# A change to a kernel

A Trainium2 kernel in raw Bass. Each change is traced through the code before it is run; then its result is given, and at the end why.

## The inputs

The reference program's inputs, by name, type and shape:

~~~text
x: float32 [32, 256, 256]
cond_1024: float32 [32, 256]
ctx_1024: float32 [32, 256, 256]
L0_xcond_W_mod: float32 [256, 1536]
L0_xcond_b_mod: float32 [1536]
L0_xcond_W_qkv: float32 [256, 768]
L0_xcond_b_qkv: float32 [768]
L0_xcond_W_proj: float32 [256, 256]
L0_xcond_b_proj: float32 [256]
L0_xcond_W_qc: float32 [256, 256]
L0_xcond_b_qc: float32 [256]
L0_xcond_W_kvc: float32 [256, 512]
L0_xcond_b_kvc: float32 [512]
L0_xcond_W_cproj: float32 [256, 256]
L0_xcond_b_cproj: float32 [256]
L0_xcond_W_mlp1: float32 [256, 1024]
L0_xcond_b_mlp1: float32 [1024]
L0_xcond_W_mlp2: float32 [1024, 256]
L0_xcond_b_mlp2: float32 [256]
~~~

## The kernel

This version passes the check below. Parts that the changes do not touch are left out, as marked.

~~~python
from contextlib import ExitStack
import concourse.bass as bass
from concourse import mybir
F32 = mybir.dt.float32
F16 = mybir.dt.float16
ALU = mybir.AluOpType
ACT = mybir.ActivationFunctionType
AX_X = mybir.AxisListType.X
P = 128
LN_EPS = 1e-6
TILES = 16
SHIFT_UNIT = 64.0
# ... lines 13 to 35 left out
BANK = {
# ... lines 37 to 39 left out
AHEAD = {
# ... lines 41 to 54 left out
    31: {"max_cross": 2, "exp_cross": 8, "k": -1, "k_hi": -1, "r_back_self": 1, "qc_lo": 1, "normc": 4,
        "split_cross": 2, "m_cross": 3, "m_copy_cross": 4, "o_gather_cross": 7, "o_recip_cross": 8,
        "o_norm_cross": 2, "o_hi_cross": 2, "cproj": -4, "x3": -10, "ln3": -9, "norm3": -8, "t3": -8, "t3_hi": -8,
        "t3_lo": -8, "xm": -8, "mlp1_0": -8, "mlp1_1": -8, "mlp1_2": -8, "mlp1_3": -8, "gelu": -8, "g_hi_0": -4,
        "g_hi_1": -4, "g_hi_2": -2, "g_hi_3": -2, "g_lo_0": 2, "g_lo_1": 2, "g_lo_2": 2, "g_lo_3": 1, "mlp2_1": 1,
        "mlp2_2": 3, "mlp2_3": -4, "y": -2, "y_add": -2, "store": -1},
}
# ... lines 62 to 70 stand in the diff
    def __init__(self, n):
        self.n, self.pair, self.u = n, n // 2, n % 2
def moment(step, n):
    lag, half, slot = PLAN[step]
    return ((n + lag) * 2 + half) * TILES + slot - AHEAD.get(n, {}).get(step, 0)
# ... lines 76 to 100 left out
        for bank in set(BANK.values()):
# ... lines 102 to 105 left out
        self.last = max(max(at for _, at in self.steps), max(self.av))
def block_kernel(nc, x, cond, ctx_in, W_mod, b_mod, W_qkv, b_qkv, W_proj, b_proj, W_qc, b_qc, W_kvc, b_kvc,
                 W_cproj, b_cproj, W_mlp1, b_mlp1, W_mlp2, b_mlp2, out):
    NB, T, D = x.shape
    F = W_mlp1.shape[1]
    C, FC = D // P, F // P
    NH = 16
    HD = D // NH
    assert (NB, T, D, HD, C, FC) == (32, 256, 256, 16, 2, 8)
    PAIRS = NH // 2
    KINDS = ("self", "cross")
# ... lines 117 to 120 left out
    with ExitStack() as stack:
# ... lines 122 to 125 left out
        def sem(name):
            return stack.enter_context(nc.semaphore(name))
        def sems(name):
            return [sem(f"{name}_{u}") for u in range(2)]
        max_ps, exp_ps, o_ps, dense_ps = psum("max_ps", 2), psum("exp_ps", 2), psum("o_ps", 1), psum("dense_ps", 3)
# ... lines 131 to 134 left out
        w_hi = {n: sb(f"{n}_hi", [P, *s], F16) for n, s in w_shapes.items()}
        w_lo = {n: sb(f"{n}_lo", [P, *s], F16) for n, s in w_shapes.items()}
        ident = sb("ident", [P, P])
        ident16 = sb("ident16", [P, P], F16)
# ... lines 139 to 141 left out
        cols_a_all = sb("cols_a_all", [P, NB, 6])
# ... lines 143 to 149 left out
        X3 = sb("X3", [P, 2, D])
        Y = sb("Y", [P, 2, D])
# ... lines 152 to 160 left out
        rows_b = sb("rows_b", [P, 2, 2, D])
# ... lines 162 to 164 left out
        V = {k: sb(f"V_{k}", [P, 2, 2, NH, 2 * HD]) for k in KINDS}
# ... lines 166 to 170 left out
        o_sb = {k: sb(f"o_sb_{k}", [P, 2, C * T]) for k in KINDS}
        o_n = {k: sb(f"o_n_{k}", [P, C, T]) for k in KINDS}
        o_d = {k: sb(f"o_d_{k}", [P, 32]) for k in KINDS}
        o_r = {k: sb(f"o_r_{k}", [P, 32]) for k in KINDS}
        o_rb = {k: sb(f"o_rb_{k}", [P, C, T]) for k in KINDS}
        ot = {k: sb(f"ot_{k}", [P, 2, C, T], F16) for k in KINDS}
        G = sb("G", [P, FC, T])
        g_split = sb("g_split", [P, 2, FC, T], F16)
# ... lines 179 to 183 left out
        ready = {n: sem(f"ready_{n}") for n in BANK}
        taken = {n: sem(f"taken_{n}") for n in BANK}
        max_ready = {k: sem(f"max_ready_{k}") for k in KINDS}
        max_taken = {k: sem(f"max_taken_{k}") for k in KINDS}
        exp_ready = {k: sem(f"exp_ready_{k}") for k in KINDS}
        exp_taken = {k: sem(f"exp_taken_{k}") for k in KINDS}
        av_done = {k: sem(f"av_done_{k}") for k in KINDS}
        mh_step = {k: sem(f"mh_step_{k}") for k in KINDS}
        o_copied = {k: sem(f"o_copied_{k}") for k in KINDS}
        o_recip = {k: sem(f"o_recip_{k}") for k in KINDS}
        o_mult = {k: sem(f"o_mult_{k}") for k in KINDS}
        ot_hi, ot_lo = ({k: sem(f"{n}_{k}") for k in KINDS} for n in ("ot_hi", "ot_lo"))
        stats_done, mv_done = ({k: sem(f"{n}_{k}") for k in LN} for n in ("stats", "mv"))
        norm_step = {k: sem(f"norm_step_{k}") for k in LN}
# ... lines 198 to 204 stand in the diff
        mrow_in = {k: sems(f"mrow_{k}") for k in KINDS}
        o_n_in, o_d_in, r_out, o_rb_in = (
            {k: sems(f"{n}_{k}") for k in KINDS} for n in ("o_n_in", "o_d_in", "r_out", "o_rb_in"))
        bias_in, cond_in, late_in = sem("bias_in"), sem("cond_in"), sem("late_in")
        mod_in, mod_rest_in, b_mod_in = sem("mod_in"), sem("mod_rest_in"), sem("b_mod_in")
        w_in = [sem(f"w_in_{i}") for i in range(4)]
        w_hi_done, w_lo_done, mlp2_lo_done = sem("w_hi_done"), sem("w_lo_done"), sem("mlp2_lo_done")
# ... lines 212 to 223 stand in the diff
        def dmas(b, n):
            return (b.pair + 1) * (16 * n)
        def wait_dmas_before(eng, pair_of_sems, b, n):
            if b.n == 0:
                return
            eng.wait_ge(pair_of_sems[1 - b.u], dmas(Batch(b.n - 1), n))
# ... lines 230 to 234 left out
        stage = {"qkv": flat(probs)[:, 0:C * 3 * D], "proj": flat(probs)[:, C * 3 * D:C * 4 * D], "mlp1": flat(G),
                 "kvc": flat(o_sb["self"]), "qc": flat(o_n["self"]), "cproj": flat(o_n["cross"]),
                 "mlp2": g_split[:].rearrange("p s f t -> p (s f t)").bitcast(F32)}
        staged = {n: t.rearrange("p (k n) -> p k n", k=w_shapes[n][0]) for n, t in stage.items()}
        W_ORDER = ("qkv", "mlp1", "kvc", "proj", "qc", "cproj", "mlp2")
        w_wait = {"qkv": (0, 16), "mlp1": (1, 16), "kvc": (2, 64), "proj": (2, 64), "qc": (2, 64), "cproj": (2, 64),
                  "mlp2": (3, 16)}
# ... lines 242 to 248 stand in the diff
        PLAIN_COLS = {"qkv": slice(2 * D, 3 * D), "qc": None, "kvc": slice(D, 2 * D)}
        def w_parts(name, w):
            parts = []
# ... lines 252 to 262 left out
        MOD = room[0:NB, 0:6 * D]
        b_mod_rows = flat(probs)[0:NB, C * 4 * D:C * 4 * D + 6 * D]
        room2 = k_stack["cross"][:].rearrange("p u a b -> p (u a b)").bitcast(F32)
        cnd, cexp, cden, crec = (room2[0:NB, i * D:(i + 1) * D] for i in range(4))
        csil, v_bias = room2[0:NB, 4 * D:5 * D], room2[0:NB, 5 * D:6 * D]
        wm = V["self"][:].rearrange("p u t h d -> p (u t h d)")
        wm2 = V["cross"][:].rearrange("p u t h d -> p (u t h d)")
# ... lines 270 to 272 left out
        cT = sb("cT", [P, C, NB])
        shT = sb("shT", [P, 2, 4, NB], F16)
# ... lines 275 to 277 left out
        b_qk_col = sb("b_qk_col", [P, 2 * C])
        b_m1_col = sb("b_m1_col", [P, FC])
        b_kvc_col = sb("b_kvc_col", [P, 2 * C])
        def three(eng, dst, a_hi, a_lo, b_hi, b_lo, first=True, last=True):
            eng.matmul(dst, a_hi, b_hi, start=first, stop=False)
            eng.matmul(dst, a_hi, b_lo, start=False, stop=False)
            return eng.matmul(dst, a_lo, b_hi, start=False, stop=last)
# ... lines 285 to 287 left out
        def _(sp):
# ... lines 289 to 322 left out
            def sp_wait(s, value):
                if value > 0:
                    sp.wait_ge(s, value)
# ... lines 326 to 339 left out
            def do_stack(b, n):
# ... lines 341 to 346 left out
                for sign, parts in ((1, (1, 2) if n[0] == "q" else (0, 1)), (0, (0,) if n[0] == "q" else (2,))):
                    sp_wait(hi_done[n] if sign else taken[n], b.n + 1)
                    stack_of = (q_stack if n[0] == "q" else k_stack)[kind]
                    for part in parts:
                        for ab in range(2):
                            at = 64 * ab + HD * part
                            nc.sync.dma_start(stack_of[at:at + HD, b.u], split[n][64 * ab:64 * ab + 64, sign]
                                              ).then_inc(stacked[n][b.u], 16)
            def mrow(b, kind):
                sp_wait(taken[f"m_{kind}"], b.n + 1)
# ... lines 357 to 362 stand in the diff
                    sp.wait_ge(w_lo_done, w_turn("qc" if kind == "self" else "cproj"))
                sp_wait(o_copied[kind], b.n * 4 + 4)
                nc.sync.dma_start(o_d[kind][:], o_sb[kind][1:P:32].rearrange("p g (a e) -> p (g a) e", e=32)
                                  ).then_inc(o_d_in[kind][b.u], 16)
                sp_wait(ot_lo[kind], b.n)
                for g in range(2):
                    nc.sync.dma_start(o_n[kind][64 * g:64 * g + 64], o_sb[kind][0:P:2, g]
                                      ).then_inc(o_n_in[kind][b.u], 16)
# ... lines 371 to 374 left out
            def r_fetch(b, kind):
                sp_wait(r_out[kind][b.u], dmas(b, 1))
                sp_wait(o_mult[kind], b.n)
                for g in range(2):
                    rows = r_dram[kind][b.u, :, g]
                    (j_step, j_n), (e_step, e_n) = [tuple(v) for v in rows.ap]
                    nc.sync.dma_start(o_rb[kind][64 * g:64 * g + 64],
# ... lines 382 to 387 stand in the diff
            def at(slot, due):
                if due("rows_out"):
                    rows_out()
# ... lines 391 to 405 left out
                for n in split:
                    if (b := due(f"stack_{n}")):
# ... lines 408 to 448 stand in the diff
                    for c in range(C):
                        mm = pe.matmul(exp_ps[0:NB, i], cT[:, c], (wm, wm2)[c][:, (i + 1) * 2 * D:(i + 2) * 2 * D],
                                       start=c == 0, stop=c == C - 1)
                mm.then_inc(pe_set, 1)
            def mod_turn():
                pe.wait_ge(dve_set, dve_value["mod_add"])
                for i in range(2 * C):
                    mm = pe.transpose(o_ps[:, 0, i * NB:(i + 1) * NB], MOD[:, 3 * D + i * P:3 * D + (i + 1) * P],
                                      ident[0:NB, 0:NB])
                mm.then_inc(pe_set, 1)
            def shift():
# ... lines 460 to 476 left out
            def row_c():
# ... lines 478 to 480 left out
                for c in range(C):
                    mm = three(pe, exp_ps[0:NB, 1, 0:D], vcT[:, 0, c], vcT[:, 1, c], w_hi["cproj"][:, c],
                               w_lo["cproj"][:, c], c == 0, c == C - 1)
                mm.then_inc(pe_set, 1)
            def gate():
                pe.wait_ge(dve_set, dve_value["row_v_out"])
                pe.wait_ge(w_lo_done, w_turn("proj"))
                for c in range(C):
                    mm = three(pe, o_ps[0:NB, 0, D:2 * D], vbT[:, 0, c], vbT[:, 1, c], w_hi["proj"][:, c],
                               w_lo["proj"][:, c], c == 0, c == C - 1)
                mm.then_inc(pe_set, 1)
            def tenant(b, unit):
                if (prev := line.tenant_before.get((unit, b.n))):
                    pe.wait_ge(taken[prev[0]], prev[1] + 1)
                return dense_ps[:, BANK[unit]]
            def turn(b, unit, k):
# ... lines 497 to 503 stand in the diff
                mm.then_inc(ready[unit], 1)
            def features_out(b, unit, src, name, col):
                if b.n == 0:
                    pe.wait_ge(w_lo_done, w_turn(name))
                ps = tenant(b, unit)
                for m in range(2):
                    for c in range(C):
                        w = slice(col + m * P, col + (m + 1) * P)
                        mm = three(pe, ps[:, m * T:(m + 1) * T], w_hi[name][:, c, w], w_lo[name][:, c, w],
                                   src[:, 0, c], src[:, 1, c], c == 0, c == C - 1)
                mm.then_inc(ready[unit], 1)
            def tokens_out(b, unit, src, name, col):
                if b.n == 0:
                    pe.wait_ge(w_lo_done, w_turn(name))
                ps = tenant(b, unit)
                for t in range(2):
                    tok = slice(t * P, (t + 1) * P)
                    for c in range(C):
                        mm = three(pe, ps[:, t * D:(t + 1) * D], src[:, 0, c, tok], src[:, 1, c, tok],
                                   w_hi[name][:, c, col:col + D], w_lo[name][:, c, col:col + D], c == 0, c == C - 1)
                mm.then_inc(ready[unit], 1)
            def turn_maxima(b, kind):
                pe.wait_ge(mh_step[kind], b.n * 2 + 2)
                ps = tenant(b, f"m_{kind}")
                for qt in range(2):
                    mm = pe.transpose(ps[:, 0:P].bitcast(F16)[:, qt * P:(qt + 1) * P],
                                      mh_wide[kind][:, 32 * qt:32 * qt + P], ident16[:])
                mm.then_inc(ready[f"m_{kind}"], 1)
            def mlp2_part(b, part):
                t, half = part // 2, part % 2
# ... lines 534 to 546 stand in the diff
                p = t // 2
                if t == 0:
                    for n in (("q", "k") if kind == "self" else ("qc", "kc")):
                        pe.wait_ge(stacked[n][b.u], dmas(b, STACK_DMAS[n]))
                    if kind == "self" and b.n == 0:
                        pe.wait_ge(dve_set, 3)
# ... lines 553 to 556 left out
                for qt in range(2):
                    for ab in range(2):
                        rows = slice(64 * ab, 64 * ab + PART)
                        mm = pe.matmul(max_ps[:, ab, qt * T:(qt + 1) * T], q_stack[kind][rows, b.u, p, qt * P:(qt + 1) * P],
# ... lines 561 to 580 left out
            def values(kind, b, g):
# ... lines 582 to 588 left out
                elif (prev := line.exp_before.get((kind, b.n))):
                    pe.wait_ge(o_copied[prev[0]], prev[1] * 4 + 4)
                for kt in range(2):
                    for j in range(4):
                        tile = 4 * g + j
                        mm = pe.matmul(o_ps[32 * j:32 * j + 32, 0, (g % 2) * T:(g % 2 + 1) * T],
                                       V[kind][:, b.u, kt, 4 * g + j], probs[:, tile % 8, kt * T:(kt + 1) * T],
                                       start=kt == 0, stop=kt == 1, tile_position=(0, 32 * j),
# ... lines 597 to 602 stand in the diff
                    mod_turn()
                if due("shift"):
                    shift()
                if due("row_v"):
                    row_v()
                if due("row_c"):
                    row_c()
# ... lines 610 to 658 left out
        def _(act):
            def split_weight(name):
                s, value = w_wait[name]
                act.wait_ge(w_in[s], value)
                for src, dst, scale in w_parts(name, w_hi[name]):
                    last = nc.scalar.activation(dst, src, ACT.Copy, scale=scale)
                last.then_inc(w_hi_done, 1)
            act.wait_ge(cond_in, 16)
            nc.scalar.activation(cexp, cnd, ACT.Exp, scale=-1.0).then_inc(act_set, 1)
            for n in range(2):
                for a in range(2):
# ... lines 670 to 676 stand in the diff
                wait_count(act, ready[reader], b.n)
                if scales is None:
                    last = nc.scalar.activation(xt[k][:, 0].rearrange("p c t -> p (c t)"), bank(unit), ACT.Copy)
                else:
                    for c in range(C):
                        last = nc.scalar.activation(xt[k][:, 0, c], bank(unit)[:, c * T:(c + 1) * T], ACT.Copy,
                                                    scale=scales[c])
                last.then_inc(hi_done[unit], 1)
            def bank(unit):
                return dense_ps[:, BANK[unit]]
# ... lines 687 to 693 left out
            def keep_values(b, unit, kind):
# ... lines 695 to 698 left out
                nc.scalar.activation(V[kind][:, b.u].rearrange("p t h (e n) -> p (t h) e n", n=2)[:, :, :, 0],
                                     bank(unit).rearrange("p (h e) -> p h e", e=HD), ACT.Copy).then_inc(taken[unit], 1)
            def gelu_hi(b, i):
                act.wait_ge(taken[f"mlp1_{i}"], b.n + 1)
                if i == 0:
                    if b.n == 0:
                        act.wait_ge(mlp2_lo_done, 1)
# ... lines 706 to 712 stand in the diff
                    kind, b, t = e
                    if t % 4 == 0:
                        if t >= 8:
                            act.wait_ge(av_done[kind], b.n * 4 + t // 4 - 1)
                        elif (prev := line.exp_before.get((kind, b.n))):
# ... lines 718 to 722 left out
                if (v := line.av.get(slot)):
                    kind, b, g = v
                    act.wait_ge(av_done[kind], b.n * 4 + g + 1)
                    if g == 0:
                        if kind == "self" and b.n == 0:
                            act.wait_ge(w_lo_done, w_turn("kvc"))
                        wait_dmas_before(act, o_d_in[kind], b, 1)
                        wait_dmas_before(act, o_n_in[kind], b, 2)
# ... lines 731 to 737 stand in the diff
                if (b := due("tc_hi")):
                    turn_hi(b, "tc", "c", None)
                if (b := due("kc_hi")):
                    if b.n == 0:
                        act.wait_ge(dve_set, dve_value["columns"])
# ... lines 743 to 749 left out
                if (b := due("gelu")):
                    nc.scalar.activation(gelu_primer[:], neg_half[:, 0:1], ACT.Gelu_apprx_tanh)
                    wait_count(act, g_lo, b.n * 4)
                    for i in range(4):
                        act.wait_ge(ready[f"mlp1_{i}"], b.n + 1)
                        for m in range(2):
                            f = 2 * i + m
                            last = nc.scalar.activation(G[:, f], bank(f"mlp1_{i}")[:, m * T:(m + 1) * T],
# ... lines 758 to 770 stand in the diff
                if (b := due("v_hi")):
                    keep_values(b, "v", "self")
                if (b := due("t2_hi")):
# ... lines 774 to 778 left out
        def _(dve):
# ... lines 780 to 784 left out
            def then(ins):
                links[0] += 1
                ins.then_inc(chain, 1)
                dve.wait_ge(chain, links[0])
            then(nc.vector.tensor_scalar_add(cden, cexp, 1.0))
            then(nc.vector.reciprocal(crec, cden))
            nc.vector.tensor_tensor(csil, cnd, crec, ALU.mult).then_inc(dve_set, 1)
            dve.wait_ge(pe_set, 1)
            nc.vector.tensor_copy(cT[:].rearrange("p c b -> p (c b)"), dense_ps[:, 0, 0:C * NB]).then_inc(dve_set, 1)
            def split_weight(name):
                dve.wait_ge(w_hi_done, w_turn(name))
                for (src, dst, scale), (_, hi, _) in zip(w_parts(name, w_lo[name]), w_parts(name, w_hi[name])):
# ... lines 797 to 818 stand in the diff
                    part = slice((i + 1) * 2 * D, (i + 2) * 2 * D)
                    last = nc.vector.tensor_tensor(MOD[:, part], exp_ps[0:NB, i], b_mod_rows[:, part], ALU.add)
                last.then_inc(dve_set, 1)
            def shift_split():
                dve.wait_ge(pe_set, pe_value["mod_turn"])
                turned = o_ps[:, 0, 0:4 * NB].rearrange("p (i c b) -> p i c b", i=2, c=C)
                nc.vector.tensor_copy(shT[:, 0, 2:4], turned[:, 0]).then_inc(dve_set, 1)
# ... lines 826 to 829 left out
            def columns():
# ... lines 831 to 855 left out
                nc.vector.tensor_tensor(bc_row, exp_ps[0:NB, 1, 0:D], b_rows["cproj"], ALU.add)
                nc.vector.tensor_tensor(gb_m, MOD[:, 5 * D:6 * D], b_rows["mlp2"], ALU.mult).then_inc(dve_set, 1)
# ... lines 858 to 861 left out
            def bank(unit):
                return dense_ps[:, BANK[unit]]
# ... lines 864 to 883 left out
            def project_lo(b, n, biases):
                dve.wait_ge(hi_done[n], b.n + 1)
                for c in range(C):
                    last = nc.vector.scalar_tensor_tensor(out=split[n][:, 0, c], in0=bank(n)[:, c * T:(c + 1) * T],
# ... lines 888 to 890 left out
            def split_maxima(b, kind):
                wait_count(dve, ready[f"m_{kind}"], b.n)
                dve.wait_ge(max_taken[kind], (b.n + 1) * TILES)
                view = mh[kind].rearrange("p q a s r -> p (q a) s r")
                top = mx[kind][:].rearrange("p q a r -> p (q a) r")
                nc.vector.tensor_scalar_mul(view[:, :, 0], top, -1.0 / SHIFT_UNIT).then_inc(mh_step[kind], 1)
                dve.wait_ge(mh_step[kind], b.n * 2 + 1)
# ... lines 898 to 906 stand in the diff
                    shift_split()
                if due("columns"):
                    columns()
                if due("shift_out"):
                    shift_out()
                if due("row_v_out"):
                    row_v_out()
# ... lines 914 to 925 left out
                if (m := line.max.get(slot)):
                    kind, b, t = m
                    dve.wait_ge(max_ready[kind], b.n * TILES + t + 2)
                    nc.vector.tensor_reduce(mx[kind][:, :, :, t // 2].rearrange("p q a -> p a q"),
                                            max_ps[:].rearrange("p a (q k) -> p a q k", q=2), AX_X, ALU.max
                                            ).then_inc(max_taken[kind], 2)
                if (b := due("ln1")):
# ... lines 933 to 943 stand in the diff
                if (b := due("x3")):
                    dve.wait_ge(ready["cproj"], b.n + 1)
                    dve.wait_ge(xc_done, b.n + 1)
                    wait_count(dve, y_done, b.n)
                    nc.vector.tensor_tensor(X3[:].rearrange("p t d -> p (t d)"), bank("cproj"),
                                            XC[:, b.u].rearrange("p t d -> p (t d)"), ALU.add).then_inc(taken["cproj"], 1)
# ... lines 950 to 958 left out
                if (b := due("x2")):
# ... lines 960 to 962 left out
                    nc.vector.tensor_tensor(X2[:, b.u], bank("proj").rearrange("p (t d) -> p t d", t=2),
                                            rows_a[:, b.u, 0:1].to_broadcast([P, 2, D]), ALU.mult).then_inc(taken["proj"], 1)
                if (b := due("ln2")):
                    dve.wait_ge(x2_done, b.n + 1)
                    statistics(b, "2", X2[:, b.u])
                if (b := due("t1_lo")):
                    turn_lo(b, "t1", "1", [cols_a_all[:, b.n, 4 + c:5 + c] for c in range(C)])
                if (b := due("q_lo")):
# ... lines 971 to 982 stand in the diff
                    project_lo(b, "qc", [cols_c[:, c:c + 1] for c in range(C)])
                if (b := due("lnc")):
                    dve.wait_ge(c_in[b.u], dmas(b, 1))
# ... lines 986 to 988 left out
        def _(pool):
            nc.gpsimd.memset(ident[:], 0.0).then_inc(ident_zero, 1)
            pool.wait_ge(ident_zero, 1)
# ... lines 992 to 998 stand in the diff
            def v_ones_set():
                pool.wait_ge(pe_set, pe_value["mod_rest"])
                for kind in KINDS:
                    last = nc.gpsimd.memset(V[kind][:], 1.0)
                last.then_inc(v_ones, 1)
            def lo_mlp2():
                pool.wait_ge(w_hi_done, len(W_ORDER))
                nc.gpsimd.tensor_tensor(w_lo["mlp2"][:], staged["mlp2"], w_hi["mlp2"][:], ALU.subtract
                                        ).then_inc(mlp2_lo_done, 1)
# ... lines 1008 to 1010 left out
            def normalise(b, k, src):
# ... lines 1012 to 1019 left out
                for t in range(2):
                    last = nc.gpsimd.tensor_scalar(xn[k][:, t], src[:, t], nm[k][:, t:t + 1], rs[k][:, t:t + 1],
                                                   ALU.add, ALU.mult)
                last.then_inc(norm_step[k], 1)
            def at(slot, due):
                if due("v_ones"):
                    v_ones_set()
                if due("lo_mlp2"):
                    lo_mlp2()
# ... lines 1029 to 1035 stand in the diff
                if (b := due("norm1")):
                    normalise(b, "1", X[:, b.u])
                if (b := due("xr")):
                    pool.wait_ge(rows_a_in[b.u], dmas(b, 1))
                    wait_count(pool, x2_done, b.n)
                    nc.gpsimd.tensor_tensor(XR[:], X[:, b.u], rows_a[:, b.u, 1:2].to_broadcast([P, 2, D]), ALU.add
# ... lines 1042 to 1052 left out
                if (b := due("xm")):
                    pool.wait_ge(taken["cproj"], b.n + 1)
                    pool.wait_ge(rows_b_in[b.u], dmas(b, 1))
                    pool.wait_ge(norm_step["3"], b.n * 3 + 3)
                    nc.gpsimd.tensor_tensor(X3[:], X3[:], rows_b[:, b.u, 1:2].to_broadcast([P, 2, D]), ALU.add
# ... lines 1058 to 1069 stand in the diff
                if (b := due("norm2")):
                    normalise(b, "2", X2[:, b.u])
                if (b := due("normc")):
# ... lines 1073 to 1090 left out
~~~

## The check

Each version is built for the chip and then run in the instruction-level simulator with its race detector on. The run must end, and the outputs must be finite and agree with the reference within bounds. A version can fail by a data race, a semaphore race, a deadlock, NaN or inf, wrong values, a read of memory that it has not written, or a refusal by the build. The simulator fills memory that was never written with NaN and refuses most reads of bytes that still belong to an earlier tile.

## Change 1, to the kernel above

~~~diff
--- before.py
+++ after.py
@@ -62,9 +62,10 @@
 PE_ORDER = ("m_self", "m_cross", "qc", "cproj", "tc", "kc", "t3", "mlp1_0", "mlp1_1", "mlp1_2", "mlp1_3", "vc", "t1",
             "proj", "mlp2", "q", "k", "v", "t2")
 AV_AFTER = 6
-FOLD = {"hi_mlp1": -25, "hi_kvc": -13, "hi_proj": -12, "hi_qc": -12, "hi_cproj": -12, "hi_mlp2": -4,
+FOLD = {"mod_0": -43, "mod_0_out": -43, "mod_0_turn": -42, "mod_0_split": -42, "hi_qkv": -44, "lo_qkv": -41,
+        "q_bias": -30, "q_bias_out": -30, "hi_mlp1": -25, "hi_kvc": -13, "hi_proj": -12, "hi_qc": -12, "hi_cproj": -12, "hi_mlp2": -4,
         "lo_mlp1": -10, "lo_kvc": -9, "lo_proj": -8, "lo_qc": -8, "lo_cproj": -7, "lo_mlp2": 1,
-        "mod_rest": -29, "mod_add": -29, "mod_turn": -25, "shift_split": -23, "columns": -9,
+        "mod_rest": -41, "mod_add": -29, "mod_turn": -25, "shift_split": -23, "columns": -9,
         "shift": -4, "shift_out": -4, "row_v": -3, "row_v_out": -2, "row_c": -3, "row_c_out": -2, "gate": -1, "gate_out": -1,
         "rows_out": 0, "row_back": 1, "k_ones": 33, "v_ones": -25}
 class Batch:
@@ -198,7 +199,7 @@
         hi_done = {n: sem(f"hi_{n}") for n in ("t1", "t2", "tc", "t3", "q", "k", "qc", "kc")}
         g_hi, g_lo = sem("g_hi"), sem("g_lo")
         xr_done, xc_done, xm_done = sem("xr_done"), sem("xc_done"), sem("xm_done")
-        x2_done, y_done = sem("x2_done"), sem("y_done")
+        x2_done, y_done, half_ready = sem("x2_done"), sem("y_done"), sem("half_ready")
         x_in, c_in, stored = sems("x_in"), sems("c_in"), sems("stored")
         rows_a_in, rows_b_in = sems("rows_a_in"), sems("rows_b_in")
         stacked = {n: sems(f"stacked_{n}") for n in split}
@@ -212,12 +213,13 @@
         zeroed, ident_zero, ident_made, v_ones = sem("zeroed"), sem("ident_zero"), sem("ident_made"), sem("v_ones")
         k_ones, rows_stored, bc_in = sem("k_ones"), sem("rows_stored"), sem("bc_in")
         pe_set, dve_set, act_set = sem("pe_set"), sem("dve_set"), sem("act_set")
-        pe_value = {n: i for i, n in enumerate(("mod_rest", "mod_turn", "shift", "row_v", "row_c", "gate"), 5)}
+        pe_value = {n: i for i, n in enumerate(("mod_0", "mod_0_turn", "mod_rest", "q_bias", "mod_turn", "shift", "row_v", "row_c", "gate"), 2)}
         dve_value = {n: i for i, n in enumerate((
-            "mod_add", "shift_hi", "shift_split", "columns", "v_bias", "shift_out", "row_v_hi", "row_v_out", "row_c_out",
-            "gate_out"), 7)}
+            "mod_0_out", "shift_0_hi", "mod_0_split", "q_bias_out", "mod_add", "shift_hi", "shift_split", "columns", "v_bias", "shift_out", "row_v_hi", "row_v_out", "row_c_out",
+            "gate_out"), 3)}
         for order in (tuple(pe_value), tuple(n for n in dve_value if n in FOLD)):
             assert [FOLD[n] for n in order] == sorted(FOLD[n] for n in order)
+        LAST = NB - 1
         QKV_OF = {"q": "self", "k": "self", "qc": "cross", "kc": "cross"}
         STACK_DMAS = {"q": 6, "k": 6, "qc": 6, "kc": 6}
         PART = 3 * HD
@@ -242,7 +244,7 @@
         def w_turn(name):
             return W_ORDER.index(name) + 1
         for part in ("hi", "lo"):
-            order = [FOLD[f"{part}_{n}"] for n in W_ORDER[1:]]
+            order = [FOLD[f"{part}_{n}"] for n in W_ORDER]
             assert order[:-1] == sorted(order[:-1])
         assert FOLD["hi_mlp2"] >= FOLD["hi_cproj"]
         STACKED_COLS = {"qkv": [(0, HD ** -0.5), (D, 1.0)], "qc": [(0, HD ** -0.5)], "kvc": [(0, 1.0)]}
@@ -357,6 +359,16 @@
                 for ab in range(2):
                     nc.sync.dma_start(q_stack[kind][64 * ab + PART:64 * ab + PART + 2, b.u],
                                       mt[kind][16 * ab:16 * ab + 16]).then_inc(mrow_in[kind][b.u], 16)
+            def o_gather_last(b, kind):
+                sp_wait(ot_lo[kind], b.n)
+                sp_wait(o_mult[kind], b.n)
+                for c in range(C):
+                    sp_wait(o_copied[kind], b.n * 4 + 2 * c + 2)
+                    for g in range(2):
+                        nc.sync.dma_start(o_rb[kind][64 * g:64 * g + 64, c], o_sb[kind][1:P:2, g, c * T:(c + 1) * T]
+                                          ).then_inc((o_d_in, o_n_in)[c][kind][b.u], 16)
+                        nc.sync.dma_start(o_n[kind][64 * g:64 * g + 64, c], o_sb[kind][0:P:2, g, c * T:(c + 1) * T]
+                                          ).then_inc((o_d_in, o_n_in)[c][kind][b.u], 16)
             def o_gather(b, kind):
                 sp_wait(o_recip[kind], b.n)
                 if b.n == 0:
@@ -382,6 +394,12 @@
                                       bass.AP(tensor=rows.tensor, offset=rows.offset,
                                               ap=[[j_step, j_n], [0, HD], [e_step, e_n]])).then_inc(o_rb_in[kind][b.u], 16)
             def store(b):
+                if b.n == LAST:
+                    for t in range(2):
+                        sp_wait(y_done, b.n + 1 + t)
+                        nc.sync.dma_start(out[b.n:b.n + 1, t * P:(t + 1) * P].rearrange("a p d -> p (a d)"), Y[:, t]
+                                          ).then_inc(stored[b.u], 16)
+                    return
                 sp_wait(y_done, b.n + 1)
                 nc.sync.dma_start(out[b.n:b.n + 1].rearrange("a (t p) d -> p (a t) d", p=P), Y[:]
                                   ).then_inc(stored[b.u], 16)
@@ -408,41 +426,48 @@
                         do_stack(b, n)
                 for kind in KINDS:
                     if (b := due(f"o_gather_{kind}")):
-                        o_gather(b, kind)
-                    if (b := due(f"r_out_{kind}")):
+                        (o_gather_last if kind == "cross" and b.n == LAST else o_gather)(b, kind)
+                    if (b := due(f"r_out_{kind}")) and not (kind == "cross" and b.n == LAST):
                         r_store(b, kind)
-                    if (b := due(f"r_back_{kind}")):
+                    if (b := due(f"r_back_{kind}")) and not (kind == "cross" and b.n == LAST):
                         r_fetch(b, kind)
                 if (b := due("store")):
                     store(b)
             slots(at)
             for u in range(2):
-                sp.wait_ge(stored[u], 16 * NB // 2)
+                sp.wait_ge(stored[u], 16 * NB // 2 + 16 * (u == LAST % 2))
         @block.tensor
         def _(pe):
-            pe.wait_ge(ident_made, 1)
+            def fill(bank, count):
+                for _ in range(count):
+                    pe.matmul(bank[:, 0:P], ident16[:], ident16[:], start=True, stop=True)
+            pe.wait_ge(ident_made, 2)
+            fill(o_ps[:, 0], 36)
             pe.wait_ge(dve_set, 1)
             for c in range(C):
                 mm = pe.transpose(dense_ps[:, 0, c * NB:(c + 1) * NB], csil[:, c * P:(c + 1) * P], ident[0:NB, 0:NB])
             mm.then_inc(pe_set, 1)
-            pe.wait_ge(dve_set, 2)
-            pe.wait_ge(mod_in, 16 * 2)
-            for c in range(C):
-                mm = pe.matmul(max_ps[0:NB, 0], cT[:, c], (wm, wm2)[c][:, 0:2 * D], start=c == 0, stop=c == C - 1)
-            mm.then_inc(pe_set, 1)
-            pe.wait_ge(dve_set, 3)
-            for i in range(2 * C):
-                mm = pe.transpose(dense_ps[:, 1, i * NB:(i + 1) * NB], MOD[:, i * P:(i + 1) * P], ident[0:NB, 0:NB])
-            mm.then_inc(pe_set, 1)
-            pe.wait_ge(dve_set, 5)
-            pe.wait_ge(w_lo_done, w_turn("qkv"))
             sh = lambda part, lo, c: shT[:, lo, 2 * part + c]
-            for m in range(2 * C):
+            def mod_0():
+                pe.wait_ge(dve_set, 2)
+                pe.wait_ge(mod_in, 16 * 2)
                 for c in range(C):
-                    w = slice(m * P, (m + 1) * P)
-                    mm = three(pe, dense_ps[:, 0, m * NB:(m + 1) * NB], w_hi["qkv"][:, c, w], w_lo["qkv"][:, c, w],
-                               sh(0, 0, c), sh(0, 1, c), c == 0, c == C - 1)
-            mm.then_inc(pe_set, 1)
+                    mm = pe.matmul(max_ps[0:NB, 0], cT[:, c], (wm, wm2)[c][:, 0:2 * D], start=c == 0, stop=c == C - 1)
+                mm.then_inc(pe_set, 1)
+            def mod_0_turn():
+                pe.wait_ge(dve_set, 3)
+                for i in range(2 * C):
+                    mm = pe.transpose(dense_ps[:, 1, i * NB:(i + 1) * NB], MOD[:, i * P:(i + 1) * P], ident[0:NB, 0:NB])
+                mm.then_inc(pe_set, 1)
+            def q_bias():
+                pe.wait_ge(dve_set, 5)
+                pe.wait_ge(w_lo_done, w_turn("qkv"))
+                for m in range(2 * C):
+                    for c in range(C):
+                        w = slice(m * P, (m + 1) * P)
+                        mm = three(pe, dense_ps[:, 0, m * NB:(m + 1) * NB], w_hi["qkv"][:, c, w], w_lo["qkv"][:, c, w],
+                                   sh(0, 0, c), sh(0, 1, c), c == 0, c == C - 1)
+                mm.then_inc(pe_set, 1)
             def mod_rest():
                 pe.wait_ge(mod_rest_in, 16 * 2)
                 for i in range(2):
@@ -497,7 +522,7 @@
                 pe.wait_ge(norm_step[k], b.n * 3 + 3)
                 ps = tenant(b, unit)
                 if unit == "t1" and b.n == 0:
-                    pe.wait_ge(dve_set, 6)
+                    pe.wait_ge(dve_set, 5)
                 for c in range(C):
                     for t in range(2):
                         mm = pe.transpose(ps[:, c * T + t * P:c * T + (t + 1) * P], xn[k][:, t, c * P:(c + 1) * P], ident[:])
@@ -534,13 +559,20 @@
                 if part == 0:
                     if b.n == 0:
                         pe.wait_ge(mlp2_lo_done, 1)
+                    pe.wait_ge(g_lo, b.n * 4 + 2)
+                    tenant(b, "mlp2")
+                if part == 1:
                     pe.wait_ge(g_lo, b.n * 4 + 4)
-                    tenant(b, "mlp2")
                 ps = dense_ps[:, BANK["mlp2"]]
+                if part >= 2 and b.n == LAST:
+                    pe.wait_ge(max_taken["cross"], NB * TILES)
+                    ps = max_ps[:, 0]
                 tok = slice(t * P, (t + 1) * P)
                 for f in range(half * FC // 2, (half + 1) * FC // 2):
                     mm = three(pe, ps[:, t * D:(t + 1) * D], g_split[:, 0, f, tok], g_split[:, 1, f, tok],
                                w_hi["mlp2"][:, f], w_lo["mlp2"][:, f], f == 0, f == FC - 1)
+                if part == 1 and b.n == LAST:
+                    mm.then_inc(half_ready, 1)
                 if part == 3:
                     mm.then_inc(ready["mlp2"], 1)
             def maxima(kind, b, t):
@@ -597,6 +629,12 @@
                                        skip_group_check=True)
                 mm.then_inc(av_done[kind], 1)
             def at(slot, due):
+                if due("mod_0"):
+                    mod_0()
+                if due("mod_0_turn"):
+                    mod_0_turn()
+                if due("q_bias"):
+                    q_bias()
                 if due("mod_rest"):
                     mod_rest()
                 if due("mod_turn"):
@@ -670,7 +708,6 @@
                     for c in range(C):
                         nc.scalar.dma_start(b_qk_col[64 * a:64 * a + 64, n * C + c:n * C + c + 1], stacked_bias(b_qkv, n * D, a, c)
                                             ).then_inc(bias_in, 16)
-            split_weight("qkv")
             def turn_hi(b, unit, k, scales):
                 act.wait_ge(ready[unit], b.n + 1)
                 reader = {"1": "v", "2": "qc", "c": "vc", "3": "mlp1_3"}[k]
@@ -706,7 +743,7 @@
                     wait_count(act, ready["mlp2"], b.n)
                 nc.scalar.activation(g_split[:, 0, 2 * i:2 * i + 2], G[:, 2 * i:2 * i + 2], ACT.Copy).then_inc(g_hi, 1)
             def at(slot, due):
-                for name in W_ORDER[1:]:
+                for name in W_ORDER:
                     if due(f"hi_{name}"):
                         split_weight(name)
                 if (e := line.exp.get(slot)):
@@ -731,7 +768,7 @@
                     cols = slice((g % 2) * T, (g % 2 + 1) * T)
                     nc.scalar.activation(o_sb[kind][:, g % 2, (g // 2) * T:(g // 2 + 1) * T], o_ps[:, 0, cols], ACT.Copy).then_inc(o_copied[kind], 1)
                 for kind in KINDS:
-                    if (b := due(f"o_hi_{kind}")):
+                    if (b := due(f"o_hi_{kind}")) and not (kind == "cross" and b.n == LAST):
                         act.wait_ge(o_mult[kind], b.n + 1)
                         wait_count(act, ready["proj" if kind == "self" else "cproj"], b.n)
                         nc.scalar.activation(ot[kind][:, 0], o_n[kind][:], ACT.Copy).then_inc(ot_hi[kind], 1)
@@ -758,13 +795,15 @@
                                                         ACT.Gelu_apprx_tanh, bias=cols_b_all[:, b.n, C + f:C + f + 1])
                         last.then_inc(taken[f"mlp1_{i}"], 1)
                 for i in range(4):
-                    if (b := due(f"g_hi_{i}")):
+                    if (b := due(f"g_hi_{i}")) and b.n < LAST - 1:
                         gelu_hi(b, i)
                 if (b := due("t1_hi")):
                     if b.n == 0:
-                        act.wait_ge(dve_set, 6)
+                        act.wait_ge(dve_set, 5)
                     turn_hi(b, "t1", "1", [cols_a_all[:, b.n, 4 + c:5 + c] for c in range(C)])
                 if (b := due("q_hi")):
+                    if b.n == 0:
+                        act.wait_ge(dve_set, 6)
                     project_hi(b, "q", [cols_a_all[:, b.n, c:c + 1] for c in range(C)])
                 if (b := due("k_hi")):
                     project_hi(b, "k", [cols_a_all[:, b.n, C + c:C + c + 1] for c in range(C)])
@@ -797,22 +836,25 @@
                     last = nc.vector.scalar_tensor_tensor(out=dst, in0=src, scalar=scale, in1=hi,
                                                           op0=ALU.mult, op1=ALU.subtract)
                 last.then_inc(w_lo_done, 1)
-            dve.wait_ge(pe_set, 2)
-            dve.wait_ge(b_mod_in, 16)
-            nc.vector.tensor_tensor(MOD[:, 0:2 * D], max_ps[0:NB, 0], b_mod_rows[:, 0:2 * D], ALU.add).then_inc(dve_set, 1)
-            dve.wait_ge(pe_set, 3)
-            turned = dense_ps[:, 1, 0:4 * NB].rearrange("p (i c b) -> p i c b", i=2, c=C)
-            nc.vector.tensor_copy(shT[:, 0, 0:2], turned[:, 0]).then_inc(dve_set, 1)
-            dve.wait_ge(dve_set, 4)
-            nc.vector.tensor_tensor(shT[:, 1, 0:2], turned[:, 0], shT[:, 0, 0:2], ALU.subtract).then_inc(dve_set, 1)
-            nc.vector.tensor_scalar_add(cols_a_all[:, :, 4:6].rearrange("p b c -> p c b"), turned[:, 1], 1.0)
-            split_weight("qkv")
-            dve.wait_ge(bias_in, 16 * 8)
-            then(nc.vector.tensor_scalar_mul(b_qk_col[:, 0:C], b_qk_col[:, 0:C], HD ** -0.5))
-            dve.wait_ge(pe_set, 4)
-            for m in range(2 * C):
-                last = nc.vector.tensor_scalar_add(cols_a_all[:, :, m], dense_ps[:, 0, m * NB:(m + 1) * NB], b_qk_col[:, m:m + 1])
-            last.then_inc(dve_set, 1)
+            def mod_0_out():
+                dve.wait_ge(pe_set, 2)
+                dve.wait_ge(b_mod_in, 16)
+                nc.vector.tensor_tensor(MOD[:, 0:2 * D], max_ps[0:NB, 0], b_mod_rows[:, 0:2 * D], ALU.add).then_inc(dve_set, 1)
+            def mod_0_split():
+                dve.wait_ge(pe_set, 3)
+                turned = dense_ps[:, 1, 0:4 * NB].rearrange("p (i c b) -> p i c b", i=2, c=C)
+                nc.vector.tensor_scalar_add(cols_a_all[:, :, 4:6].rearrange("p b c -> p c b"), turned[:, 1], 1.0)
+                nc.vector.tensor_copy(shT[:, 0, 0:2], turned[:, 0]).then_inc(dve_set, 1)
+                dve.wait_ge(dve_set, 4)
+                nc.vector.tensor_tensor(shT[:, 1, 0:2], turned[:, 0], shT[:, 0, 0:2], ALU.subtract).then_inc(dve_set, 1)
+            def q_bias_out():
+                dve.wait_ge(bias_in, 16 * 8)
+                then(nc.vector.tensor_scalar_mul(b_qk_col[:, 0:C], b_qk_col[:, 0:C], HD ** -0.5))
+                dve.wait_ge(pe_set, pe_value["q_bias"])
+                for m in range(2 * C):
+                    last = nc.vector.tensor_scalar_add(cols_a_all[:, :, m], dense_ps[:, 0, m * NB:(m + 1) * NB],
+                                                       b_qk_col[:, m:m + 1])
+                last.then_inc(dve_set, 1)
             def mod_add():
                 dve.wait_ge(pe_set, pe_value["mod_rest"])
                 for i in range(2):
@@ -898,9 +940,15 @@
                 nc.vector.scalar_tensor_tensor(out=view[:, :, 1], in0=top, scalar=-1.0 / SHIFT_UNIT, in1=view[:, :, 0],
                                                op0=ALU.mult, op1=ALU.subtract).then_inc(mh_step[kind], 1)
             def at(slot, due):
-                for name in W_ORDER[1:-1]:
+                for name in W_ORDER[:-1]:
                     if due(f"lo_{name}"):
                         split_weight(name)
+                if due("mod_0_out"):
+                    mod_0_out()
+                if due("mod_0_split"):
+                    mod_0_split()
+                if due("q_bias_out"):
+                    q_bias_out()
                 if due("mod_add"):
                     mod_add()
                 if due("shift_split"):
@@ -933,11 +981,20 @@
                     dve.wait_ge(x_in[b.u], dmas(b, 1))
                     statistics(b, "1", X[:, b.u])
                 for kind in KINDS:
-                    if (b := due(f"o_recip_{kind}")):
+                    if (b := due(f"o_recip_{kind}")) and kind == "cross" and b.n == LAST:
+                        dve.wait_ge(ready["cproj"], b.n)
+                        for c in range(C):
+                            dve.wait_ge((o_d_in, o_n_in)[c][kind][b.u], b.pair * 16 * (c + 1) + 16 * 4)
+                            then(nc.vector.reciprocal(o_rb[kind][:, c], o_rb[kind][:, c]))
+                            then(nc.vector.tensor_tensor(o_n[kind][:, c], o_n[kind][:, c], o_rb[kind][:, c], ALU.mult))
+                            then(nc.vector.tensor_copy(ot[kind][:, 0, c], o_n[kind][:, c]))
+                            last = nc.vector.tensor_tensor(ot[kind][:, 1, c], o_n[kind][:, c], ot[kind][:, 0, c], ALU.subtract)
+                        last.then_inc(ot_lo[kind], 1)
+                    elif b:
                         dve.wait_ge(o_d_in[kind][b.u], dmas(b, 1))
                         wait_dmas_before(dve, r_out[kind], b, 1)
                         nc.vector.reciprocal(o_r[kind][:], o_d[kind][:]).then_inc(o_recip[kind], 1)
-                    if (b := due(f"o_lo_{kind}")):
+                    if (b := due(f"o_lo_{kind}")) and not (kind == "cross" and b.n == LAST):
                         dve.wait_ge(ot_hi[kind], b.n + 1)
                         nc.vector.tensor_tensor(ot[kind][:, 1], o_n[kind][:], ot[kind][:, 0], ALU.subtract
                                                 ).then_inc(ot_lo[kind], 1)
@@ -971,12 +1028,32 @@
                     project_lo(b, "q", [cols_a_all[:, b.n, c:c + 1] for c in range(C)])
                 if (b := due("k_lo")):
                     project_lo(b, "k", [cols_a_all[:, b.n, C + c:C + c + 1] for c in range(C)])
-                if (b := due("y")):
+                if (b := due("y")) and b.n == LAST:
+                    dve.wait_ge(rows_b_in[b.u], dmas(b, 1))
+                    wait_dmas_before(dve, stored, b, 1)
+                    dve.wait_ge(xm_done, b.n + 1)
+                    for t in range(2):
+                        dve.wait_ge(half_ready if t == 0 else ready["mlp2"], 1 if t == 0 else b.n + 1)
+                        then(nc.vector.tensor_tensor(Y[:, t], (bank("mlp2") if t == 0 else max_ps[:, 0])[:, t * D:(t + 1) * D], rows_b[:, b.u, 0], ALU.mult))
+                        nc.vector.tensor_tensor(Y[:, t], Y[:, t], X3[:, t], ALU.add).then_inc(y_done, 1)
+                elif b:
                     dve.wait_ge(ready["mlp2"], b.n + 1)
                     dve.wait_ge(rows_b_in[b.u], dmas(b, 1))
                     wait_dmas_before(dve, stored, b, 1)
                     nc.vector.tensor_tensor(Y[:], bank("mlp2").rearrange("p (t d) -> p t d", t=2),
                                             rows_b[:, b.u, 0:1].to_broadcast([P, 2, D]), ALU.mult).then_inc(taken["mlp2"], 1)
+                for i in range(4):
+                    if (b := due(f"g_hi_{i}")) and b.n >= LAST - 1:
+                        dve.wait_ge(taken[f"mlp1_{i}"], b.n + 1)
+                        if i == 0:
+                            dve.wait_ge(ready["mlp2"], b.n)
+                            dve.wait_ge(g_hi, b.n * 4)
+                            dve.wait_ge(g_lo, b.n * 4)
+                        nc.vector.tensor_copy(g_split[:, 0, 2 * i:2 * i + 2], G[:, 2 * i:2 * i + 2]).then_inc(g_hi, 1)
+                    if (b := due(f"g_lo_{i}")) and b.n >= LAST - 1:
+                        dve.wait_ge(g_hi, b.n * 4 + i + 1)
+                        nc.vector.tensor_tensor(g_split[:, 1, 2 * i:2 * i + 2], G[:, 2 * i:2 * i + 2],
+                                                g_split[:, 0, 2 * i:2 * i + 2], ALU.subtract).then_inc(g_lo, 1)
                 if (b := due("t2_lo")):
                     turn_lo(b, "t2", "2", None)
                 if (b := due("qc_lo")):
@@ -992,7 +1069,7 @@
             nc.gpsimd.affine_select(out=ident[:], in_=ident[:], compare_op=ALU.not_equal, fill=1.0, base=0,
                                     pattern=[[-1, P]], channel_multiplier=1).then_inc(ident_made, 1)
             pool.wait_ge(ident_made, 1)
-            nc.gpsimd.tensor_copy(ident16[:], ident[:])
+            nc.gpsimd.tensor_copy(ident16[:], ident[:]).then_inc(ident_made, 1)
             nc.gpsimd.memset(neg_half[:], -0.5)
             pool.wait_ge(dve_set, 2)
             nc.gpsimd.memset(k_stack["self"][:], SHIFT_UNIT).then_inc(zeroed, 1)
@@ -1029,7 +1106,7 @@
                 if due("k_ones"):
                     k_ones_set()
                 for kind in KINDS:
-                    if (b := due(f"o_norm_{kind}")):
+                    if (b := due(f"o_norm_{kind}")) and not (kind == "cross" and b.n == LAST):
                         pool.wait_ge(o_n_in[kind][b.u], dmas(b, 2))
                         pool.wait_ge(o_rb_in[kind][b.u], dmas(b, 2))
                         nc.gpsimd.tensor_tensor(o_n[kind][:], o_n[kind][:], o_rb[kind][:], ALU.mult).then_inc(o_mult[kind], 1)
@@ -1058,12 +1135,12 @@
                                             ).then_inc(xm_done, 1)
                 if (b := due("norm3")):
                     normalise(b, "3", X3)
-                if (b := due("y_add")):
+                if (b := due("y_add")) and b.n < LAST:
                     pool.wait_ge(taken["mlp2"], b.n + 1)
                     pool.wait_ge(xm_done, b.n + 1)
                     nc.gpsimd.tensor_tensor(Y[:], Y[:], X3[:], ALU.add).then_inc(y_done, 1)
                 for i in range(4):
-                    if (b := due(f"g_lo_{i}")):
+                    if (b := due(f"g_lo_{i}")) and b.n < LAST - 1:
                         pool.wait_ge(g_hi, b.n * 4 + i + 1)
                         nc.gpsimd.tensor_tensor(g_split[:, 1, 2 * i:2 * i + 2], G[:, 2 * i:2 * i + 2],
                                                 g_split[:, 0, 2 * i:2 * i + 2], ALU.subtract).then_inc(g_lo, 1)
~~~

### Trace

1. Hunks in order.
- FOLD gains `mod_0`, `mod_0_turn`, `q_bias`, `hi_qkv` and `lo_qkv`; `mod_rest` moves from -29 to -41.
- Semaphore `half_ready` is added. `pe_value` now starts at 2, `dve_value` at 3, and `LAST` = 31.
- SP gets `o_gather_last` (o_rb, o_n, o_d_in, o_n_in), a two-part store, and skipped r_store/r_fetch for cross 31.
- PE gets `fill` on o_ps, the prologue as slot functions, t1 waiting for 5, and mlp2 parts 2 and 3 of batch 31 in max_ps bank 0.
- ACT drops o_hi for cross 31 and g_hi for batches 30 and 31.
- DVE gets the folded prologue, the last cross normalisation, the last y, and g_hi/g_lo for 30 and 31.
- Pool increments ident_made a second time and drops the matching work.

2. Set-up counts. PE: csil transposes give 1, mod_0 2, mod_0_turn 3, mod_rest 4, q_bias 5, mod_turn 6. Slots -43, -42, -41, -30, -25, -4, -3, -3, -1 are sorted. DVE: csil 1, cT 2, mod_0_out 3, shT hi 4, mod_0_split 5, q_bias_out 6, mod_add 7, as before. Slots -43, -42, -30, -29, -23, -9, -4, -2, -2, -1 are sorted. `lo_qkv` -41 precedes `lo_mlp1` -10, and the hi side is sorted too. The assertions hold.

3. Can the folded prologue lock up? mod_0 needs dve_set 2 and mod_in; mod_0_out needs pe_set 2; mod_0_turn needs 3; mod_0_split needs pe_set 3. q_bias at -30 needs 5 and w_lo_done 1, which DVE gives at -41 after ACT's hi at -44. q_bias_out waits for `pe_value["q_bias"]` = 5. There is no cycle. The start of the slot range is in left-out lines.

4. Does t1 with the weaker wait 5 read unfinished columns? `tensor_scalar_add(cols_a_all[:, :, 4:6]...)` now stands before the copy and the subtraction, and the subtraction raises dve_set to 5. VectorE is strict FIFO, so 5 covers it. q_hi reads columns 0:2 after its new wait for 6; q_lo follows hi_done q.

5. Does q_bias in dense bank 0 meet a dense tenant? Before, t1 waited for 6, after q_bias_out had read bank 0. Now t1 may go ahead of q_bias. If a first tenant sits in bank 0 around slot -30, nothing printed orders it with q_bias or q_bias_out. BANK and PLAN are left out, so this stays a risk. Bank 1, read by mod_0_split, is covered by 5.

6. mod_rest at -41 holds exp_ps until mod_add at -29. The printed set-up writer of that bank in between is none; row_c comes at -3. v_ones waits for pe_set 4, which is after both readers of wm and wm2.

7. `fill` reads ident16 after `ident_made` 2; the Pool copy makes the second increment, and affine_select gave the first. The operands are fp16 128x128 and the output is 128 fp32 columns of o_ps with start=True. Later o_ps writers are on PE, whose matmuls keep order, and nobody reads the fill.

8. Last cross gather: b.n 31, pair 15, u 1. Before it, o_d_in[1] = 15·16 = 240 and o_n_in[1] = 15·32 = 480. For c=0 four DMAs bring o_d_in to 304, and DVE waits for 240+64. For c=1 o_n_in reaches 544, and DVE waits for 480+64. These are full counts, as the Trainium skill's DMA page asks. Old waits on 240 and 480 are finished: SP first waits `o_mult` 31 and `ot_lo` 31.

9. Contents: AV puts group g in o_sb[:, g % 2, (g//2)*T...]; for c=0, g is 0 and 1, so o_copied 31·4+2 suffices. V interleaves value and one, so odd partitions hold denominators and even ones hold values. o_rb from `1:P:2` lines up with o_n from `0:P:2`. Partition steps sit in dim 0. o_rb's old reader is covered by o_mult 31, o_n's by ot_lo 31.

10. DVE's normalisation chains reciprocal, multiply and copy by `then`, so each same-engine read after write has a semaphore. ot's old reader is closed by `ready["cproj"]` 31. ot_lo reaches 32; ot_hi[cross] stays at 31. Whether the left-out cproj caller waits on ot_hi is not visible. r_out and o_recip lose their last increments along with their printed consumers.

11. g_hi/g_lo: ACT and Pool reach 120 after batch 29. DVE at batch 30, i=0 waits for g_hi 120, g_lo 120 and ready mlp2 30, then adds; at 31 it waits for 124. Two engines never increment at the same time. Gelu of 31 waits for g_lo 124 before it overwrites G.

12. Does the shared DVE stream put g_lo_i before g_hi_i? At 31, g_hi_0 is moved 4 later and g_lo_0 2 earlier, so the plan gap must be at least 6; for i=1 6, i=2 4, i=3 3. In an equal slot the loop emits hi first. If the gap were smaller, DVE would wait for its own later increment. PLAN is left out, so it is an open deadlock risk, with y against g_lo_3 of the same sort.

13. mlp2: part 0 needs chunks f 0..3, which are i 0 and 1, hence g_lo +2; part 1 waits +4. At 31, parts 2 and 3 go to max_ps after max_taken cross 32·16 = 512, which all eight reductions of each batch give. half_ready follows part 1, where token half 0 is complete. The part 2 bank differs from the one that DVE reads for t=0. The start at f=0 opens its own group there.

14. Last y: `stored[0]` 256 means batch 30 was stored, so y_done was 31; DVE makes 32 and 33. Store parts wait for 32 and 33. stored[1] ends at 15·16+32 = 272, equal to 256+16. X3 is covered by xm_done 32. taken mlp2 stays at 31; the only printed consumers are Pool's y_add, skipped, and tenant(), where batch 31 is the last mlp2. The multiply reads one PSUM input, which is legal.

15. Store view: `"a p d -> p (a d)"` with a of size 1 gives [128, 256] against Y[:, t] of the same shape. A one-sized merge names the same addresses, so no fault follows from the printed lines.

16. Weighing: all printed counts and orders agree. The riskiest new accesses are bank 0 in q_bias and the g_hi/g_lo order on DVE, both resting on unseen tables. The riskiest printed access, max_ps taken for mlp2, is closed by `pe.wait_ge(max_taken["cross"], NB * TILES)`. The forecast is a pass, with deadlock next and a data race after it.

Verdict before the run: it passes the check (chance of passing: 68 in 100).

### Result

The version passed the check. It also gave the right result on a Trainium2 chip.

## Why change 1 passed

A near version failed with a semaphore race:

~~~text
SemaphoreRace: SP (I-2529) increments semaphore 213:o_n_in_cross_1 from 544 to 560 and is not ordered after DVE (I-26525)'s wait for it >= 544, which can be met by SP (I-2524) (incremented it to 496), SP (I-2525) (incremented it to 512), SP (I-2526) (incremented it to 528), SP (I-2527) (incremented it to 544) and also by SP (I-2525) (incremented it to 512), SP (I-2526) (incremented it to 528), SP (I-2527) (incremented it to 544) and this update: on hardware the wait may pass after either.
~~~

From that version to this one:

~~~diff
--- before.py
+++ after.py
@@ -367,7 +367,7 @@
                     for g in range(2):
                         nc.sync.dma_start(o_rb[kind][64 * g:64 * g + 64, c], o_sb[kind][1:P:2, g, c * T:(c + 1) * T]
-                                          ).then_inc(o_n_in[kind][b.u], 16)
+                                          ).then_inc((o_d_in, o_n_in)[c][kind][b.u], 16)
                         nc.sync.dma_start(o_n[kind][64 * g:64 * g + 64, c], o_sb[kind][0:P:2, g, c * T:(c + 1) * T]
-                                          ).then_inc(o_n_in[kind][b.u], 16)
+                                          ).then_inc((o_d_in, o_n_in)[c][kind][b.u], 16)
             def o_gather(b, kind):
                 sp_wait(o_recip[kind], b.n)
@@ -565,4 +565,7 @@
                     pe.wait_ge(g_lo, b.n * 4 + 4)
                 ps = dense_ps[:, BANK["mlp2"]]
+                if part >= 2 and b.n == LAST:
+                    pe.wait_ge(max_taken["cross"], NB * TILES)
+                    ps = max_ps[:, 0]
                 tok = slice(t * P, (t + 1) * P)
                 for f in range(half * FC // 2, (half + 1) * FC // 2):
@@ -982,5 +985,5 @@
                         dve.wait_ge(ready["cproj"], b.n)
                         for c in range(C):
-                            dve.wait_ge(o_n_in[kind][b.u], b.pair * 16 * 2 + 16 * 4 * (c + 1))
+                            dve.wait_ge((o_d_in, o_n_in)[c][kind][b.u], b.pair * 16 * (c + 1) + 16 * 4)
                             then(nc.vector.reciprocal(o_rb[kind][:, c], o_rb[kind][:, c]))
                             then(nc.vector.tensor_tensor(o_n[kind][:, c], o_n[kind][:, c], o_rb[kind][:, c], ALU.mult))
@@ -1032,5 +1035,5 @@
                     for t in range(2):
                         dve.wait_ge(half_ready if t == 0 else ready["mlp2"], 1 if t == 0 else b.n + 1)
-                        then(nc.vector.tensor_tensor(Y[:, t], bank("mlp2")[:, t * D:(t + 1) * D], rows_b[:, b.u, 0], ALU.mult))
+                        then(nc.vector.tensor_tensor(Y[:, t], (bank("mlp2") if t == 0 else max_ps[:, 0])[:, t * D:(t + 1) * D], rows_b[:, b.u, 0], ALU.mult))
                         nc.vector.tensor_tensor(Y[:, t], Y[:, t], X3[:, t], ALU.add).then_inc(y_done, 1)
                 elif b:
~~~

The easiest place to break is the cross normalisation of batch 31, where DVE starts on chunk `c = 0` while the DMAs of `c = 1` may still be in flight. The deciding line is `.then_inc((o_d_in, o_n_in)[c][kind][b.u], 16)`, with the matching wait `b.pair * 16 * (c + 1) + 16 * 4`. With pair 15, `o_d_in` goes from 240 to 304 through the four DMAs of chunk 0. `o_n_in` goes from 480 to 544 through the four of chunk 1. Each wait asks for the full count, and no other DMA can fill it.

The near version put all eight DMAs on `o_n_in`: 480 to 608, with waits at 544 and 608. Its message names that first wait. I-2524 to I-2527 bring the count to 544, but I-2529 also increments the semaphore and is ordered neither after the wait nor after all the increments that the wait counted. It could therefore replace I-2524, whose data may not have landed. SP holds chunk 1 back only by `sp_wait(o_copied[kind], b.n * 4 + 2 * c + 2)`, which does not depend on DVE's wait.

The message states the rule. The DMA page of the Trainium skill gives the same hazard on the chip: two in-flight DMAs that share one semaphore can let a wait pass before the first has fully landed. The near version on a chip: not run.

The two versions also differ in the bank of mlp2 parts 2 and 3 of batch 31. The message does not concern that difference. In the near version DVE could read token half 0 from the mlp2 bank while PE still wrote half 1 into it. The PSUM page of the Trainium skill calls such access by two engines to one bank and quadrant a collision, and `ps = max_ps[:, 0]` avoids it.

The trace in hindsight. The forecast was right. Step 8 decided it: it counted four DMAs per semaphore, 240 to 304 and 480 to 544, with waits equal to those totals. It did not say what one shared semaphore would allow, and step 16 named other places as riskier.

Steps 5 and 12 left doubts that rested on left-out `PLAN` and `BANK` lines: a dense bank 0 overlap around `q_bias`, and DVE waiting for its own later `g_hi`. The pass in the simulator shows that neither occurs there, and the separate chip run gave the right result. Step 10's open question about `ot_hi` and step 3's about the start of the slot range are settled in the same way, since the run ended with correct values.

To carry over. When a change splits a transfer into chunks so that a consumer can start on the first, check that no DMA of a later chunk can increment the semaphore of the first chunk's wait before that wait has passed, unless that DMA is ordered after the increments that the wait counts.
